# A change to a kernel

A Trainium2 kernel in raw Bass. Each change is traced through the code before it is run; then its result is given, and at the end why.

## The inputs

From the reference program:

~~~python
kernel_name = 'mk_cond_resid_d1_seqx_r2_cf21ce'
_drawn_inputs = setup_inputs
def setup_inputs(seed: int=0):
    np.random.seed(seed)
    _w = jnp.asarray
    def _rec_inputs():
        import jax
        import jax.numpy as jnp
        _rk = jax.random.key(seed)
        x = -0.0003929 + 0.9999 * jax.random.normal(jax.random.fold_in(_rk, 1), (32, 512, 512), jnp.float32)
        _lenS = 512 - jax.random.randint(jax.random.fold_in(_rk, 7), (32,), 0, max(1, 512 // 4) + 1, jnp.int32)
        _lenS2 = 512 - jax.random.randint(jax.random.fold_in(_rk, 8), (32,), 0, max(1, 512 // 4) + 1, jnp.int32)
        fside_Bx1x1024x16_0 = 0.00222621 + 0.99962 * jax.random.normal(jax.random.fold_in(_rk, 11), (32, 1, 512, 16), jnp.float32)
        cond_1024 = -0.00745576 + 0.997402 * jax.random.normal(jax.random.fold_in(_rk, 12), (32, 512), jnp.float32)
        return (x, fside_Bx1x1024x16_0, cond_1024)
    x, fside_Bx1x1024x16_0, cond_1024 = _rec_inputs()
    def _L0_cond_setup():
        import jax, jax.numpy as jnp
        import numpy as np
        B, F_, IN, OUT, R = (32, 256, 512, 512, 16)
        key = jax.random.key(seed)
        ks = jax.random.split(key, 6)
        x = jax.random.normal(ks[0], (B, F_, IN), dtype=jnp.float32)
        u = jax.random.normal(ks[1], (B, 1, OUT, R), dtype=jnp.float32)
        v = jax.random.normal(ks[2], (B, 1, IN, R), dtype=jnp.float32)
        b = jax.random.normal(ks[3], (B, 1, OUT), dtype=jnp.float32)
        lim = 1.0 / np.sqrt(IN)
        W = jax.random.uniform(ks[4], (OUT, IN), minval=-lim, maxval=lim, dtype=jnp.float32)
        fc_bias = jax.random.uniform(ks[5], (OUT,), minval=-lim, maxval=lim, dtype=jnp.float32)
        return {'x': x, 'u': u, 'v': v, 'b': b, 'W': W, 'fc_bias': fc_bias}
    _L0_cond_all = _L0_cond_setup()
    _L0_cond_in = {k: v for k, v in _L0_cond_all.items() if k in ('W', 'fc_bias')}
    del _L0_cond_all
    return {'x': x, 'fside_Bx1x1024x16_0': fside_Bx1x1024x16_0, 'cond_1024': cond_1024, 'L0_cond_W': _L0_cond_in['W'], 'L0_cond_fc_bias': _L0_cond_in['fc_bias']}
def setup_inputs(seed=0):
    import zlib
    import numpy as np
    out = dict(_drawn_inputs(seed))
    spreads = {}
    factors = {'fside_Bx1x1024x16_0': 8.0, 'L0_cond_fc_bias': 3.98}
    for name, (base, spread) in spreads.items():
        noise = np.random.default_rng([zlib.crc32(name.encode()), seed]).standard_normal(out[name].shape)
        drawn = base * np.exp(spread * noise) if base else spread * noise
        out[name] = jnp.asarray(drawn.astype(out[name].dtype))
    for name, factor in factors.items():
        out[name] = (out[name] * factor).astype(out[name].dtype)
    return out
~~~

## The kernel

This version passes the check below.

~~~python
from contextlib import ExitStack
import concourse.bass as bass
from concourse import mybir
P = 128
def cond_residual_kernel(nc, x_t, w_t, factors, cond, fc_bias, out_t):
    fp32 = mybir.dt.float32
    fp32r = mybir.dt.float32r
    ALU = mybir.AluOpType
    ACT = mybir.ActivationFunctionType
    BATCHES, FEATURES, ROWS = x_t.shape
    CHUNKS = FEATURES // P
    UNROLL = 4
    GROUPS = BATCHES // UNROLL
    RANK = factors.shape[0] // UNROLL
    UPDATE_SCALE = 1.0 / (FEATURES * RANK)
    X_SLOTS = UNROLL
    SLOTS = 2
    STACK = 4
    STACK_DMAS = 5
    HALF = CHUNKS // 2
    ctx = ExitStack()
    with ctx:
        def sb(name, shape, dt):
            return ctx.enter_context(nc.sbuf_tensor(name, shape, dt))
        def ps(name, shape, dt):
            return ctx.enter_context(nc.psum_tensor(name, shape, dt))
        def sem(name):
            return ctx.enter_context(nc.semaphore(name))
        base_w = sb("base_w", [P, CHUNKS, FEATURES], fp32)
        full_w = sb("full_w", [P, CHUNKS, FEATURES], fp32)
        w_high = [sb(f"w_high{s}", [P, CHUNKS, FEATURES], fp32r) for s in range(SLOTS)]
        w_low = [sb(f"w_low{s}", [P, CHUNKS, FEATURES], fp32r) for s in range(SLOTS)]
        x_in = [sb(f"x_in{s}", [P, CHUNKS, ROWS], fp32) for s in range(X_SLOTS)]
        x_high = [sb(f"x_high{s}", [P, CHUNKS, ROWS], fp32r) for s in range(SLOTS)]
        x_low = [sb(f"x_low{s}", [P, CHUNKS, ROWS], fp32r) for s in range(SLOTS)]
        result = [sb(f"result{s}", [P, CHUNKS, ROWS], fp32) for s in range(SLOTS)]
        f_first = sb("f_first", [RANK, FEATURES], fp32)
        f_parts = sb("f_parts", [UNROLL * RANK, GROUPS, 3, FEATURES], fp32)
        f_stack = [sb(f"f_stack{s}", [STACK * RANK, 2, FEATURES], fp32r) for s in range(SLOTS)]
        cond_sb = sb("cond_sb", [P, BATCHES, CHUNKS], fp32)
        fc_sb = sb("fc_sb", [P, CHUNKS], fp32)
        bias = sb("bias", [P, BATCHES * CHUNKS], fp32)
        update = ps("update", [P, CHUNKS, FEATURES], fp32)
        y = [ps(f"y{m}", [P, ROWS], fp32) for m in range(CHUNKS)]
        f_first_loaded = sem("f_first_loaded")
        f_loaded = [sem("f_loaded_group0"), sem("f_loaded_rest")]
        bias_loaded = sem("bias_loaded")
        w_loaded = [sem(f"w_loaded{c}") for c in range(CHUNKS)]
        x_first_loaded = [sem(f"x_first_loaded{c}") for c in range(CHUNKS)]
        x_loaded = [sem(f"x_loaded{s}") for s in range(X_SLOTS)]
        f_high_ready = sem("f_high_ready")
        f_low_ready = sem("f_low_ready")
        stacked = [sem(f"stacked{s}") for s in range(SLOTS)]
        bias_ready = sem("bias_ready")
        update_ready = sem("update_ready")
        full_w_ready = sem("full_w_ready")
        w_high_ready = sem("w_high_ready")
        w_low_ready = sem("w_low_ready")
        x_high_ready = sem("x_high_ready")
        x_low_ready = sem("x_low_ready")
        y_ready = sem("y_ready")
        gelu_ready = sem("gelu_ready")
        result_ready = sem("result_ready")
        stored = [sem(f"stored{s}") for s in range(SLOTS)]
        def made(b):
            return CHUNKS + b
        def batch_chunks(dram, b, chunks):
            return dram[bass.ds(b, 1)].rearrange("a (p c) f -> p (a c) f", c=CHUNKS)[:, chunks, :]
        def groups(engine, step):
            for j in range(UNROLL):
                step(0, j)
            with engine.Fori(1, GROUPS - 1) as t:
                for j in range(UNROLL):
                    step(t, j)
            for j in range(UNROLL):
                step(GROUPS - 1, j)
        def is_first(t, j):
            return isinstance(t, int) and t == 0 and j == 0
        def is_last(t, j):
            return isinstance(t, int) and t == GROUPS - 1 and j == UNROLL - 1
        def next_batch(t, j):
            return t + (j + 1) // UNROLL, (j + 1) % UNROLL
        block = ctx.enter_context(nc.Block())
        @block.sync
        def _(sp):
            def load_x(t, j):
                sp.dma_start(x_in[j][:, :, :],
                             batch_chunks(x_t, UNROLL * t + j, slice(0, CHUNKS))).then_inc(x_loaded[j], 16)
            def stack_factors(t, j):
                parts = f_parts[j * RANK:(j + 1) * RANK, bass.ds(t, 1), :, :].rearrange("r a h i -> r (a h) i")
                slot = j % SLOTS
                high, low = parts[:, 0:1, :], parts[:, 1:2, :]
                for g, sides, pair in ((0, slice(0, 2), high.to_broadcast([RANK, 2, FEATURES])),
                                       (1, slice(0, 2), parts[:, 0:2, :]),
                                       (2, slice(0, 1), low), (2, slice(1, 2), high),
                                       (3, slice(0, 2), low.to_broadcast([RANK, 2, FEATURES]))):
                    sp.dma_start(f_stack[slot][g * RANK:(g + 1) * RANK, sides, :].bitcast(fp32),
                                 pair).then_inc(stacked[slot], 16)
            sp.dma_start(f_first[:, :], factors[0:RANK, 0, :]).then_inc(f_first_loaded, 16)
            for c in range(CHUNKS):
                sp.dma_start(base_w[:, c, :], w_t[:, c, :]).then_inc(w_loaded[c], 16)
                sp.dma_start(x_in[0][:, c, :],
                             x_t[0].rearrange("(p c) f -> p c f", c=CHUNKS)[:, c, :]).then_inc(x_first_loaded[c], 16)
                if c == 1:
                    sp.dma_start(f_parts[:, 0, 2, :], factors[:, 0, :]).then_inc(f_loaded[0], 16)
            sp.dma_start(cond_sb[:, :, :], cond).then_inc(bias_loaded, 16)
            sp.dma_start(fc_sb[:, :], fc_bias).then_inc(bias_loaded, 16)
            load_x(0, 1)
            sp.wait_ge(f_low_ready, 1)
            stack_factors(0, 1)
            stack_factors(0, 2)
            sp.dma_start(f_parts[:, 1:GROUPS, 2, :], factors[:, 1:GROUPS, :]).then_inc(f_loaded[1], 16)
            for j in range(2, X_SLOTS):
                load_x(0, j)
            def step(t, j):
                b = UNROLL * t + j
                last_group = isinstance(t, int) and t == GROUPS - 1
                if not (last_group and j >= UNROLL - 3):
                    t3, j3 = t + (j + 3) // UNROLL, (j + 3) % UNROLL
                    sp.wait_ge(update_ready, made(b + 1))
                    stack_factors(t3, j3)
                for h in range(2):
                    sp.wait_ge(result_ready, 2 * b + h + 1)
                    half = slice(h * HALF, (h + 1) * HALF)
                    sp.dma_start(batch_chunks(out_t, b, half),
                                 result[j % SLOTS][:, half, :]).then_inc(stored[j % SLOTS], 16)
                if j == 0 and not last_group:
                    sp.wait_ge(f_low_ready, t + 2)
                if not last_group:
                    load_x(t + 1, j)
            groups(sp, step)
            for s in range(SLOTS):
                sp.wait_ge(stored[s], 2 * 16 * BATCHES // SLOTS)
        @block.scalar
        def _(act):
            def split_factors(t):
                act.wait_ge(f_loaded[0 if isinstance(t, int) and t == 0 else 1], 16)
                nc.scalar.activation(f_parts[:, bass.ds(t, 1), 0, :].bitcast(fp32r),
                                     f_parts[:, bass.ds(t, 1), 2, :], ACT.Copy).then_inc(f_high_ready, 1)
            def split_x(t, j):
                act.wait_ge(x_loaded[j], 16 * (t + 1) if j else 16 * t)
                b = UNROLL * t + j
                if not (isinstance(t, int) and b < SLOTS):
                    act.wait_ge(y_ready, CHUNKS * (b - 1))
                nc.scalar.activation(x_high[j % SLOTS][:, :, :], x_in[j][:, :, :],
                                     ACT.Copy).then_inc(x_high_ready, 1)
            def split_w(t, j):
                act.wait_ge(full_w_ready, made(UNROLL * t + j))
                nc.scalar.activation(w_high[j % SLOTS][:, :, :], full_w[:, :, :],
                                     ACT.Copy).then_inc(w_high_ready, 1)
            for c in range(CHUNKS):
                act.wait_ge(x_first_loaded[c], 16)
                nc.scalar.activation(x_high[0][:, c, :], x_in[0][:, c, :], ACT.Copy).then_inc(x_high_ready, 1)
                act.wait_ge(full_w_ready, c + 1)
                nc.scalar.activation(w_high[0][:, c, :], full_w[:, c, :], ACT.Copy).then_inc(w_high_ready, 1)
                if c == 1:
                    split_factors(0)
            act.wait_ge(bias_ready, 1)
            def step(t, j):
                b = UNROLL * t + j
                last_group = isinstance(t, int) and t == GROUPS - 1
                tn, jn = next_batch(t, j)
                if not is_last(t, j):
                    split_x(tn, jn)
                if j == 0 and not last_group:
                    split_factors(t + 1)
                for m in range(CHUNKS):
                    act.wait_ge(y_ready, CHUNKS * b + m + 1)
                    if m == 0 and not (isinstance(t, int) and b < SLOTS):
                        act.wait_ge(stored[j % SLOTS], 2 * 16 * (UNROLL // SLOTS * t + j // SLOTS))
                    nc.scalar.activation(result[j % SLOTS][:, m, :], y[m][:, :], ACT.Gelu,
                                         bias=bias[:, bass.ds(b * CHUNKS + m, 1)]).then_inc(gelu_ready, 1)
                    if m == 0 and not is_last(t, j):
                        split_w(tn, jn)
            groups(act, step)
        @block.vector
        def _(dve):
            def low_part(out, whole, high, ready):
                nc.vector.tensor_tensor(out, whole, high.bitcast(fp32), ALU.subtract).then_inc(ready, 1)
            def full_weights(chunks):
                nc.vector.scalar_tensor_tensor(full_w[:, chunks, :], update[:, chunks, :], UPDATE_SCALE,
                                               base_w[:, chunks, :], ALU.mult, ALU.add).then_inc(full_w_ready, 1)
            def low_factors(t):
                dve.wait_ge(f_high_ready, t + 1)
                low_part(f_parts[:, bass.ds(t, 1), 1, :].bitcast(fp32r), f_parts[:, bass.ds(t, 1), 2, :],
                         f_parts[:, bass.ds(t, 1), 0, :], f_low_ready)
            for c in range(CHUNKS):
                one = slice(c, c + 1)
                dve.wait_ge(update_ready, c + 1)
                dve.wait_ge(w_loaded[c], 16)
                full_weights(one)
                dve.wait_ge(x_high_ready, c + 1)
                low_part(x_low[0][:, one, :], x_in[0][:, one, :], x_high[0][:, one, :], x_low_ready)
                dve.wait_ge(w_high_ready, c + 1)
                low_part(w_low[0][:, one, :], full_w[:, one, :], w_high[0][:, one, :], w_low_ready)
                if c == 1:
                    low_factors(0)
            dve.wait_ge(bias_loaded, 2 * 16)
            nc.vector.tensor_tensor(bias[:, :].rearrange("p (b m) -> p b m", m=CHUNKS), cond_sb[:, :, :],
                                    fc_sb[:, :].rearrange("p (a m) -> p a m", a=1)
                                    .to_broadcast([P, BATCHES, CHUNKS]), ALU.add).then_inc(bias_ready, 1)
            def add_x(t, j, h):
                dve.wait_ge(gelu_ready, CHUNKS * (UNROLL * t + j) + (h + 1) * HALF)
                part = result[j % SLOTS][:, h * HALF:(h + 1) * HALF, :]
                nc.vector.tensor_tensor(part, part, x_in[j][:, h * HALF:(h + 1) * HALF, :],
                                        ALU.add).then_inc(result_ready, 1)
            def step(t, j):
                b = UNROLL * t + j
                tn, jn = next_batch(t, j)
                slot = jn % SLOTS
                if not is_last(t, j):
                    dve.wait_ge(update_ready, made(b + 1))
                    dve.wait_ge(w_high_ready, made(b))
                    dve.wait_ge(w_low_ready, made(b))
                    full_weights(slice(0, CHUNKS))
                if not is_first(t, j):
                    tp, jp = (t, j - 1) if j else (t - 1, UNROLL - 1)
                    add_x(tp, jp, 1)
                if not is_last(t, j):
                    dve.wait_ge(x_high_ready, made(b + 1))
                    low_part(x_low[slot][:, :, :], x_in[jn][:, :, :], x_high[slot][:, :, :], x_low_ready)
                    dve.wait_ge(w_high_ready, made(b + 1))
                    low_part(w_low[slot][:, :, :], full_w[:, :, :], w_high[slot][:, :, :], w_low_ready)
                if j == 0 and not (isinstance(t, int) and t == GROUPS - 1):
                    low_factors(t + 1)
                add_x(t, j, 0)
            groups(dve, step)
            add_x(GROUPS - 1, UNROLL - 1, 1)
        @block.tensor
        def _(pe):
            def products(slot, m, c):
                cols = slice(m * P, (m + 1) * P)
                nc.tensor.matmul(y[m][:, :], w_high[slot][:, c, cols], x_high[slot][:, c, :],
                                 start=(c == 0), stop=False)
                nc.tensor.matmul(y[m][:, :], w_high[slot][:, c, cols], x_low[slot][:, c, :],
                                 start=False, stop=False)
                mm = nc.tensor.matmul(y[m][:, :], w_low[slot][:, c, cols], x_high[slot][:, c, :],
                                      start=False, stop=(c == CHUNKS - 1))
                if c == CHUNKS - 1:
                    mm.then_inc(y_ready, 1)
            def first_update(c):
                nc.tensor.matmul(update[:, c, :], f_first[:, c * P:(c + 1) * P], f_first[:, :],
                                 start=True, stop=True).then_inc(update_ready, 1)
            def rank_update(t, j):
                slot = j % SLOTS
                b = UNROLL * t + j
                uses = UNROLL // SLOTS * t + (j // SLOTS + 1 if slot else j // SLOTS)
                pe.wait_ge(stacked[slot], 16 * STACK_DMAS * uses)
                pe.wait_ge(full_w_ready, made(b - 1))
                for c in range(CHUNKS):
                    mm = nc.tensor.matmul(update[:, c, :], f_stack[slot][:, 0, c * P:(c + 1) * P],
                                          f_stack[slot][:, 1, :], start=True, stop=True)
                mm.then_inc(update_ready, 1)
            pe.wait_ge(f_first_loaded, 16)
            first_update(0)
            first_update(1)
            for c in range(CHUNKS):
                if c == 2:
                    rank_update(0, 1)
                pe.wait_ge(x_low_ready, c + 1)
                pe.wait_ge(w_low_ready, c + 1)
                for m in range(CHUNKS):
                    products(0, m, c)
                if c < 2:
                    first_update(c + 2)
            def step(t, j):
                b = UNROLL * t + j
                slot = j % SLOTS
                if is_first(t, j):
                    return
                if not is_last(t, j):
                    rank_update(*next_batch(t, j))
                pe.wait_ge(x_low_ready, made(b))
                pe.wait_ge(w_low_ready, made(b))
                for m in range(CHUNKS):
                    pe.wait_ge(gelu_ready, CHUNKS * (b - 1) + m + 1)
                    for c in range(CHUNKS):
                        products(slot, m, c)
            groups(pe, step)
def kernel(x, fside_Bx1x1024x16_0, cond_1024, L0_cond_W, L0_cond_fc_bias):
    import numpy as np
    import concourse.bacc as bacc
    from concourse import mybir as _mybir
    from concourse.bass_utils import run_bass_kernel_spmd
    x = np.asarray(x)
    batches, rows, features = x.shape
    chunks = features // P
    rank = fside_Bx1x1024x16_0.shape[-1]
    x_t = np.ascontiguousarray(x.transpose(0, 2, 1))
    w_t = np.ascontiguousarray(np.asarray(L0_cond_W).reshape(P, chunks, P, chunks).transpose(2, 3, 1, 0)
                               .reshape(P, chunks, features))
    factors = np.asarray(fside_Bx1x1024x16_0).reshape(batches // 4, 4, P, chunks, rank)
    factors = np.ascontiguousarray(factors.transpose(1, 4, 0, 3, 2).reshape(4 * rank, batches // 4, features))
    cond = np.ascontiguousarray(np.asarray(cond_1024).reshape(batches, P, chunks).transpose(1, 0, 2))
    fc_bias = np.ascontiguousarray(np.asarray(L0_cond_fc_bias).reshape(P, chunks))
    nc = bacc.Bacc("TRN2", target_bir_lowering=False, num_devices=1)
    arrays = {"x_t": x_t, "w_t": w_t, "factors": factors, "cond": cond, "fc_bias": fc_bias}
    args = [nc.dram_tensor(name, a.shape, _mybir.dt.from_np(a.dtype), kind="ExternalInput").ap()
            for name, a in arrays.items()]
    out_t = nc.dram_tensor("out_t", x_t.shape, _mybir.dt.float32, kind="ExternalOutput").ap()
    cond_residual_kernel(nc, *args, out_t)
    got = run_bass_kernel_spmd(nc, [arrays], core_ids=[0])
    return np.ascontiguousarray(got.results[0]["out_t"].transpose(0, 2, 1))
~~~

## The check

Each version is built for the chip and then run in the instruction-level simulator with its race detector on. The run must end, and the outputs must be finite and agree with the reference within bounds. A version can fail by a data race, a semaphore race, a deadlock, NaN or inf, wrong values, a read of memory that it has not written, or a refusal by the build. The simulator fills memory that was never written with NaN and refuses most reads of bytes that still belong to an earlier tile.

## Change 1, to the kernel above

~~~diff
--- before.py
+++ after.py
@@ -18,6 +18,8 @@
     STACK = 4
     STACK_DMAS = 5
     HALF = CHUNKS // 2
+    PIECEWISE = 2
+    WARM_UPS = 12
     ctx = ExitStack()
     with ctx:
         def sb(name, shape, dt):
@@ -36,10 +38,12 @@
         result = [sb(f"result{s}", [P, CHUNKS, ROWS], fp32) for s in range(SLOTS)]
         f_first = sb("f_first", [RANK, FEATURES], fp32)
         f_parts = sb("f_parts", [UNROLL * RANK, GROUPS, 3, FEATURES], fp32)
-        f_stack = [sb(f"f_stack{s}", [STACK * RANK, 2, FEATURES], fp32r) for s in range(SLOTS)]
+        f_stack = [sb(f"f_stack{s}", [P, 2, FEATURES], fp32r) for s in range(SLOTS)]
         cond_sb = sb("cond_sb", [P, BATCHES, CHUNKS], fp32)
         fc_sb = sb("fc_sb", [P, CHUNKS], fp32)
         bias = sb("bias", [P, BATCHES * CHUNKS], fp32)
+        idle = sb("idle", [P, ROWS], mybir.dt.bfloat16)
+        idle_gelu = sb("idle_gelu", [P, 1], fp32)
         update = ps("update", [P, CHUNKS, FEATURES], fp32)
         y = [ps(f"y{m}", [P, ROWS], fp32) for m in range(CHUNKS)]
         f_first_loaded = sem("f_first_loaded")
@@ -52,6 +56,8 @@
         f_low_ready = sem("f_low_ready")
         stacked = [sem(f"stacked{s}") for s in range(SLOTS)]
         bias_ready = sem("bias_ready")
+        idle_zeroed = sem("idle_zeroed")
+        stack_zeroed = sem("stack_zeroed")
         update_ready = sem("update_ready")
         full_w_ready = sem("full_w_ready")
         w_high_ready = sem("w_high_ready")
@@ -63,7 +69,11 @@
         result_ready = sem("result_ready")
         stored = [sem(f"stored{s}") for s in range(SLOTS)]
         def made(b):
-            return CHUNKS + b
+            if isinstance(b, int) and b < PIECEWISE:
+                return CHUNKS * (b + 1)
+            return CHUNKS * PIECEWISE + b - (PIECEWISE - 1)
+        def piecewise(t, j):
+            return isinstance(t, int) and UNROLL * t + j < PIECEWISE
         def batch_chunks(dram, b, chunks):
             return dram[bass.ds(b, 1)].rearrange("a (p c) f -> p (a c) f", c=CHUNKS)[:, chunks, :]
         def groups(engine, step):
@@ -96,16 +106,18 @@
                                        (3, slice(0, 2), low.to_broadcast([RANK, 2, FEATURES]))):
                     sp.dma_start(f_stack[slot][g * RANK:(g + 1) * RANK, sides, :].bitcast(fp32),
                                  pair).then_inc(stacked[slot], 16)
-            sp.dma_start(f_first[:, :], factors[0:RANK, 0, :]).then_inc(f_first_loaded, 16)
             for c in range(CHUNKS):
                 sp.dma_start(base_w[:, c, :], w_t[:, c, :]).then_inc(w_loaded[c], 16)
+                if c == 0:
+                    sp.dma_start(f_first[:, :], factors[0:RANK, 0, :]).then_inc(f_first_loaded, 16)
                 sp.dma_start(x_in[0][:, c, :],
                              x_t[0].rearrange("(p c) f -> p c f", c=CHUNKS)[:, c, :]).then_inc(x_first_loaded[c], 16)
                 if c == 1:
                     sp.dma_start(f_parts[:, 0, 2, :], factors[:, 0, :]).then_inc(f_loaded[0], 16)
+            load_x(0, 1)
             sp.dma_start(cond_sb[:, :, :], cond).then_inc(bias_loaded, 16)
             sp.dma_start(fc_sb[:, :], fc_bias).then_inc(bias_loaded, 16)
-            load_x(0, 1)
+            sp.wait_ge(stack_zeroed, SLOTS)
             sp.wait_ge(f_low_ready, 1)
             stack_factors(0, 1)
             stack_factors(0, 2)
@@ -119,18 +131,20 @@
                     t3, j3 = t + (j + 3) // UNROLL, (j + 3) % UNROLL
                     sp.wait_ge(update_ready, made(b + 1))
                     stack_factors(t3, j3)
-                for h in range(2):
-                    sp.wait_ge(result_ready, 2 * b + h + 1)
-                    half = slice(h * HALF, (h + 1) * HALF)
-                    sp.dma_start(batch_chunks(out_t, b, half),
-                                 result[j % SLOTS][:, half, :]).then_inc(stored[j % SLOTS], 16)
+                parts = [slice(0, HALF), slice(HALF, CHUNKS)]
+                if is_last(t, j):
+                    parts[1:] = [slice(m, m + 1) for m in range(HALF, CHUNKS)]
+                for n, part in enumerate(parts):
+                    sp.wait_ge(result_ready, 2 * b + n + 1)
+                    sp.dma_start(batch_chunks(out_t, b, part),
+                                 result[j % SLOTS][:, part, :]).then_inc(stored[j % SLOTS], 16)
                 if j == 0 and not last_group:
                     sp.wait_ge(f_low_ready, t + 2)
                 if not last_group:
                     load_x(t + 1, j)
             groups(sp, step)
-            for s in range(SLOTS):
-                sp.wait_ge(stored[s], 2 * 16 * BATCHES // SLOTS)
+            sp.wait_ge(stored[0], 2 * 16 * BATCHES // SLOTS)
+            sp.wait_ge(stored[1], 2 * 16 * BATCHES // SLOTS + 16 * (HALF - 1))
         @block.scalar
         def _(act):
             def split_factors(t):
@@ -148,11 +162,18 @@
                 act.wait_ge(full_w_ready, made(UNROLL * t + j))
                 nc.scalar.activation(w_high[j % SLOTS][:, :, :], full_w[:, :, :],
                                      ACT.Copy).then_inc(w_high_ready, 1)
-            for c in range(CHUNKS):
-                act.wait_ge(x_first_loaded[c], 16)
-                nc.scalar.activation(x_high[0][:, c, :], x_in[0][:, c, :], ACT.Copy).then_inc(x_high_ready, 1)
-                act.wait_ge(full_w_ready, c + 1)
-                nc.scalar.activation(w_high[0][:, c, :], full_w[:, c, :], ACT.Copy).then_inc(w_high_ready, 1)
+            def high_pieces(b, c):
+                if b == 0:
+                    act.wait_ge(x_first_loaded[c], 16)
+                else:
+                    act.wait_ge(x_loaded[b], 16)
+                nc.scalar.activation(x_high[b][:, c, :], x_in[b][:, c, :], ACT.Copy).then_inc(x_high_ready, 1)
+                act.wait_ge(full_w_ready, CHUNKS * b + c + 1)
+                nc.scalar.activation(w_high[b][:, c, :], full_w[:, c, :], ACT.Copy).then_inc(w_high_ready, 1)
+            act.wait_ge(idle_zeroed, 1)
+            nc.scalar.activation(idle_gelu[:, :], idle[:, 0:1], ACT.Gelu)
+            for c in range(CHUNKS):
+                high_pieces(0, c)
                 if c == 1:
                     split_factors(0)
             act.wait_ge(bias_ready, 1)
@@ -160,8 +181,13 @@
                 b = UNROLL * t + j
                 last_group = isinstance(t, int) and t == GROUPS - 1
                 tn, jn = next_batch(t, j)
-                if not is_last(t, j):
+                if piecewise(tn, jn):
+                    for c in range(CHUNKS):
+                        high_pieces(b + 1, c)
+                elif not is_last(t, j):
                     split_x(tn, jn)
+                    if piecewise(t, j):
+                        split_w(tn, jn)
                 if j == 0 and not last_group:
                     split_factors(t + 1)
                 for m in range(CHUNKS):
@@ -170,7 +196,7 @@
                         act.wait_ge(stored[j % SLOTS], 2 * 16 * (UNROLL // SLOTS * t + j // SLOTS))
                     nc.scalar.activation(result[j % SLOTS][:, m, :], y[m][:, :], ACT.Gelu,
                                          bias=bias[:, bass.ds(b * CHUNKS + m, 1)]).then_inc(gelu_ready, 1)
-                    if m == 0 and not is_last(t, j):
+                    if m == 0 and not is_last(t, j) and not piecewise(t, j):
                         split_w(tn, jn)
             groups(act, step)
         @block.vector
@@ -184,60 +210,89 @@
                 dve.wait_ge(f_high_ready, t + 1)
                 low_part(f_parts[:, bass.ds(t, 1), 1, :].bitcast(fp32r), f_parts[:, bass.ds(t, 1), 2, :],
                          f_parts[:, bass.ds(t, 1), 0, :], f_low_ready)
-            for c in range(CHUNKS):
-                one = slice(c, c + 1)
-                dve.wait_ge(update_ready, c + 1)
-                dve.wait_ge(w_loaded[c], 16)
+            def pieces(b, c):
+                n, one = CHUNKS * b + c + 1, slice(c, c + 1)
+                dve.wait_ge(update_ready, n)
+                if b == 0:
+                    dve.wait_ge(w_loaded[c], 16)
+                else:
+                    dve.wait_ge(w_high_ready, n - CHUNKS)
+                    dve.wait_ge(w_low_ready, n - CHUNKS)
                 full_weights(one)
-                dve.wait_ge(x_high_ready, c + 1)
-                low_part(x_low[0][:, one, :], x_in[0][:, one, :], x_high[0][:, one, :], x_low_ready)
-                dve.wait_ge(w_high_ready, c + 1)
-                low_part(w_low[0][:, one, :], full_w[:, one, :], w_high[0][:, one, :], w_low_ready)
+                dve.wait_ge(x_high_ready, n)
+                low_part(x_low[b][:, one, :], x_in[b][:, one, :], x_high[b][:, one, :], x_low_ready)
+                dve.wait_ge(w_high_ready, n)
+                low_part(w_low[b][:, one, :], full_w[:, one, :], w_high[b][:, one, :], w_low_ready)
+            for c in range(CHUNKS):
+                pieces(0, c)
                 if c == 1:
                     low_factors(0)
             dve.wait_ge(bias_loaded, 2 * 16)
             nc.vector.tensor_tensor(bias[:, :].rearrange("p (b m) -> p b m", m=CHUNKS), cond_sb[:, :, :],
                                     fc_sb[:, :].rearrange("p (a m) -> p a m", a=1)
                                     .to_broadcast([P, BATCHES, CHUNKS]), ALU.add).then_inc(bias_ready, 1)
-            def add_x(t, j, h):
-                dve.wait_ge(gelu_ready, CHUNKS * (UNROLL * t + j) + (h + 1) * HALF)
-                part = result[j % SLOTS][:, h * HALF:(h + 1) * HALF, :]
-                nc.vector.tensor_tensor(part, part, x_in[j][:, h * HALF:(h + 1) * HALF, :],
-                                        ALU.add).then_inc(result_ready, 1)
+            def add_x(t, j, chunks):
+                dve.wait_ge(gelu_ready, CHUNKS * (UNROLL * t + j) + chunks.stop)
+                part = result[j % SLOTS][:, chunks, :]
+                nc.vector.tensor_tensor(part, part, x_in[j][:, chunks, :], ALU.add).then_inc(result_ready, 1)
             def step(t, j):
                 b = UNROLL * t + j
                 tn, jn = next_batch(t, j)
                 slot = jn % SLOTS
-                if not is_last(t, j):
+                if piecewise(tn, jn):
+                    for c in range(CHUNKS):
+                        pieces(b + 1, c)
+                elif not is_last(t, j):
                     dve.wait_ge(update_ready, made(b + 1))
                     dve.wait_ge(w_high_ready, made(b))
                     dve.wait_ge(w_low_ready, made(b))
                     full_weights(slice(0, CHUNKS))
                 if not is_first(t, j):
                     tp, jp = (t, j - 1) if j else (t - 1, UNROLL - 1)
-                    add_x(tp, jp, 1)
-                if not is_last(t, j):
+                    add_x(tp, jp, slice(HALF, CHUNKS))
+                if not is_last(t, j) and not piecewise(tn, jn):
                     dve.wait_ge(x_high_ready, made(b + 1))
                     low_part(x_low[slot][:, :, :], x_in[jn][:, :, :], x_high[slot][:, :, :], x_low_ready)
                     dve.wait_ge(w_high_ready, made(b + 1))
                     low_part(w_low[slot][:, :, :], full_w[:, :, :], w_high[slot][:, :, :], w_low_ready)
                 if j == 0 and not (isinstance(t, int) and t == GROUPS - 1):
                     low_factors(t + 1)
-                add_x(t, j, 0)
+                add_x(t, j, slice(0, HALF))
             groups(dve, step)
-            add_x(GROUPS - 1, UNROLL - 1, 1)
+            for m in range(HALF, CHUNKS):
+                add_x(GROUPS - 1, UNROLL - 1, slice(m, m + 1))
+        @block.gpsimd
+        def _(pool):
+            nc.gpsimd.memset(idle[:, :], 0.0).then_inc(idle_zeroed, 1)
+            for s in range(SLOTS):
+                nc.gpsimd.memset(f_stack[s][STACK * RANK:P, :, :].bitcast(fp32), 0.0).then_inc(stack_zeroed, 1)
         @block.tensor
         def _(pe):
-            def products(slot, m, c):
-                cols = slice(m * P, (m + 1) * P)
-                nc.tensor.matmul(y[m][:, :], w_high[slot][:, c, cols], x_high[slot][:, c, :],
+            def high_high(slot, m, c):
+                nc.tensor.matmul(y[m][:, :], w_high[slot][:, c, m * P:(m + 1) * P], x_high[slot][:, c, :],
                                  start=(c == 0), stop=False)
-                nc.tensor.matmul(y[m][:, :], w_high[slot][:, c, cols], x_low[slot][:, c, :],
+            def high_low(slot, m, c):
+                nc.tensor.matmul(y[m][:, :], w_high[slot][:, c, m * P:(m + 1) * P], x_low[slot][:, c, :],
                                  start=False, stop=False)
-                mm = nc.tensor.matmul(y[m][:, :], w_low[slot][:, c, cols], x_high[slot][:, c, :],
+            def low_high(slot, m, c):
+                mm = nc.tensor.matmul(y[m][:, :], w_low[slot][:, c, m * P:(m + 1) * P], x_high[slot][:, c, :],
                                       start=False, stop=(c == CHUNKS - 1))
                 if c == CHUNKS - 1:
                     mm.then_inc(y_ready, 1)
+            def piece(b, c):
+                n = CHUNKS * b + c + 1
+                pe.wait_ge(x_high_ready, n)
+                pe.wait_ge(w_high_ready, n)
+                for m in range(CHUNKS):
+                    if b > 0 and c == 0:
+                        pe.wait_ge(gelu_ready, CHUNKS * (b - 1) + m + 1)
+                    high_high(b, m, c)
+                pe.wait_ge(x_low_ready, n)
+                for m in range(CHUNKS):
+                    high_low(b, m, c)
+                pe.wait_ge(w_low_ready, n)
+                for m in range(CHUNKS):
+                    low_high(b, m, c)
             def first_update(c):
                 nc.tensor.matmul(update[:, c, :], f_first[:, c * P:(c + 1) * P], f_first[:, :],
                                  start=True, stop=True).then_inc(update_ready, 1)
@@ -246,23 +301,24 @@
                 b = UNROLL * t + j
                 uses = UNROLL // SLOTS * t + (j // SLOTS + 1 if slot else j // SLOTS)
                 pe.wait_ge(stacked[slot], 16 * STACK_DMAS * uses)
+                if piecewise(t, j):
+                    pe.wait_ge(stack_zeroed, SLOTS)
                 pe.wait_ge(full_w_ready, made(b - 1))
                 for c in range(CHUNKS):
                     mm = nc.tensor.matmul(update[:, c, :], f_stack[slot][:, 0, c * P:(c + 1) * P],
                                           f_stack[slot][:, 1, :], start=True, stop=True)
-                mm.then_inc(update_ready, 1)
+                    if piecewise(t, j) or c == CHUNKS - 1:
+                        mm.then_inc(update_ready, 1)
+            pe.wait_ge(idle_zeroed, 1)
+            for _ in range(WARM_UPS):
+                nc.tensor.matmul(y[0][:, :], idle[:, 0:P], idle[:, :], start=True, stop=True)
             pe.wait_ge(f_first_loaded, 16)
-            first_update(0)
-            first_update(1)
-            for c in range(CHUNKS):
-                if c == 2:
+            for c in range(CHUNKS):
+                first_update(c)
+            for c in range(CHUNKS):
+                if c == CHUNKS - 1:
                     rank_update(0, 1)
-                pe.wait_ge(x_low_ready, c + 1)
-                pe.wait_ge(w_low_ready, c + 1)
-                for m in range(CHUNKS):
-                    products(0, m, c)
-                if c < 2:
-                    first_update(c + 2)
+                piece(0, c)
             def step(t, j):
                 b = UNROLL * t + j
                 slot = j % SLOTS
@@ -270,12 +326,18 @@
                     return
                 if not is_last(t, j):
                     rank_update(*next_batch(t, j))
+                if piecewise(t, j):
+                    for c in range(CHUNKS):
+                        piece(b, c)
+                    return
                 pe.wait_ge(x_low_ready, made(b))
                 pe.wait_ge(w_low_ready, made(b))
                 for m in range(CHUNKS):
                     pe.wait_ge(gelu_ready, CHUNKS * (b - 1) + m + 1)
                     for c in range(CHUNKS):
-                        products(slot, m, c)
+                        high_high(slot, m, c)
+                        high_low(slot, m, c)
+                        low_high(slot, m, c)
             groups(pe, step)
 def kernel(x, fside_Bx1x1024x16_0, cond_1024, L0_cond_W, L0_cond_fc_bias):
     import numpy as np
~~~

### Trace

1. Hunks in order. Constants: CHUNKS=4, RANK=16, GROUPS=8, HALF=2.
- `PIECEWISE = 2`, `WARM_UPS = 12`.
- `f_stack` grows from 64 to 128 partitions; new `idle` [128,512] bf16 and `idle_gelu`.
- New semaphores `idle_zeroed`, `stack_zeroed`.
- `made`: made(0)=4, made(1)=8, made(b)=b+7 otherwise.
- SP: loads reordered; wait on `stack_zeroed`; last batch stored in three parts; new final `stored` waits.
- ACT: `high_pieces` for batches 0 and 1; a dummy Gelu; `split_w` moved for step b=1, dropped for b=0.
- DVE: `pieces`; `add_x` by slice; three adds for batch 31.
- GpSimd: new block of three memsets.
- PE: `products` split in three; `piece`; warm-up matmuls into `y[0]`; four `first_update` up front; `rank_update(0, 1)` moved to c==3 and incrementing per chunk.

2. Space. Per partition: `base_w`, `full_w` 16 KiB; weights, x and result tiles 14×8=112 KiB; `f_first` 2; `f_parts` 48; `f_stack` 8 (unchanged per partition); `cond_sb`, `bias`, `fc_sb` about 1; `idle` 1. About 188 KiB, against about 208 usable. PSUM stays at 8 banks.

3. Counts. `update_ready`, `full_w_ready` and the four high/low semaphores get 4 increments for batch 0, 4 for batch 1, then one each: batch 2 gives 9=made(2), batch 31 gives 38=made(31). Inside `Fori`, t≥1, so b≥4 and b-1≥3; the register form b+7 is right for every call. `piecewise` is false there.

4. Stores. Slot 0: 16 batches×2×16=512. Slot 1: 512+16=528, and `16 * (HALF - 1)` is 16. Batch 31 waits for `result_ready` 63, 64, 65. DVE gives 62 with batch 30's second half, 63 with batch 31's first half, then 64 and 65 for chunks 2 and 3, behind `gelu_ready` 127 and 128. The counts meet.

5. Memsets. `f_stack[s][64:128]` is written as fp32 through a bitcast, in SBUF, from GpSimd, starting at partition 64. PE waits `stack_zeroed` 2 before `rank_update(0, 1)`, the first read of either slot, and every later update follows on PE. The stack DMAs fill partitions 0–63, both sides, so all 128 rows are written and the zero rows add nothing. Whether the build demands that an fp32r matmul operand be produced as fp32r, the Trainium skill does not say; this stays a refusal risk. The three memsets touch different tensors.

6. Warm-ups. `idle` is read by PE and ACT after `wait_ge(idle_zeroed, 1)`. The output is 512 fp32 columns, one bank. `high_high(0, 0, 0)` has `start=True` and overwrites `y[0]`; the Trainium skill, PSUM page, states that matmuls complete in program order. `idle_gelu` is never read. The Gelu's neighbour on ACT is a Copy on `x_in[0]`, sharing no bytes.

7. Prologue deadlock? PE issues four `first_update` (update_ready 4), each on its own bank. DVE `pieces(0, c)` needs those, `w_loaded[c]` and ACT's highs; ACT needs `full_w_ready` c+1. At c==3 PE waits `stacked[1]` 80 and `full_w_ready` 4. The stack needs `f_low_ready` 1, from `low_factors(0)` after `pieces(0, 1)`, which needs no later PE work. `full_w_ready` 4 also shows that DVE has finished reading all four update banks before the rewrite.

8. Batch 1 pieces. DVE `pieces(1, c)` waits `update_ready` 5+c, then `w_high_ready` and `w_low_ready` c+1, covering ACT's and DVE's own reads of `full_w[:, c]`. DVE reads update bank c while PE may write bank c+1: different banks. ACT `high_pieces(1, c)` waits `x_loaded[1]` 16 and `full_w_ready` 5+c; slot 1 has no earlier reader. ACT runs all four pieces before batch 0's Gelus, and PE `piece(1, 0)` waits `gelu_ready` 1..4. Do the pieces need PE work later than that? They need only `rank_update(0, 1)`, issued in the prologue. DVE's `add_x(0, 0, …)` comes after them. No cycle forms.

9. PE step b=1: `rank_update(0, 2)` waits `stacked[0]` 80 (uses=1) and `full_w_ready` made(1)=8; update_ready becomes 9. Could `stacked[1]` 80 be met by later DMAs? SP step 0 restacks slot 1 only after `update_ready` 8, which follows that wait and the last matmul of batch 1's update. SP step 1 restacks slot 0 after 9. Both are closed by `sp.wait_ge(update_ready, made(b + 1))`.

10. ACT step b=1: `split_x(0, 2)` waits `y_ready` 4 before overwriting `x_high[0]`. All four increments sit on `low_high` at c=3, the last PE reads of batch 0. DVE's reads of `x_high[0]`: PE `piece(0, c)` waits `x_low_ready` n, so `y_ready` 4 covers them. `split_w(0, 2)` then overwrites `w_high[0]`, after the same `y_ready` wait, with `w_low_ready` 4 behind it, and waits `full_w_ready` 9. DVE gives that at its step b=1 after update 9 and `w_high_ready`, `w_low_ready` 8, none needing batch 1's Gelus.

11. DVE step b=1 overwrites `x_low[0]` after `x_high_ready` 9 and `w_low[0]` after `w_high_ready` 9; both increments follow ACT's `y_ready` 4 wait. `add_x(0, 0, slice(2, 4))` needs `gelu_ready` 4, given in ACT step 0. Then `add_x(0, 1, slice(0, 2))` needs 6, from `y_ready` 5 and 6, which `piece(1, 3)` gives after `w_low_ready` 8.

12. Bank conflicts on `y`. In `piece`, y_ready for m fires on the last write to `y[m]`; later `low_high` go to other banks. Batch 1's first write to `y[m]` waits `gelu_ready` m+1. Batch 2 waits 4+m+1. Four groups interleave in four banks, each started once.

13. Step b=2. PE `rank_update(0, 3)`: `stacked[1]` 160, `full_w_ready` 9; products wait lows at 9, which imply highs at 9. ACT `split_x(0, 3)` waits `y_ready` 8; Gelu m=0 waits `y_ready` 9, `stored[0]` 32; `split_w` writes `w_high[1]` after `full_w_ready` 10. DVE needs update 10 and highs/lows 9 for that. Middle trip b=13: DVE waits update 21, weights 20; PE waits lows 20, gelu 49..52. Last, b=31: lows 38, no update.

14. `piece` drops the old low waits ahead of the first matmul; `high_high` reads only highs, under `x_high_ready` and `w_high_ready` n, which count one per chunk in ACT order. `x_loaded[1]` 16 is unambiguous, since its next load follows `result_ready` 4. `result[1]` chunks 2 and 3 of batch 31 are stored separately, each behind its own count.

15. No fault was found that is certain. The riskiest new access is the early `split_w(0, 2)` into `w_high[0]`, closed by `act.wait_ge(y_ready, CHUNKS * (b - 1))` in the preceding `split_x`. Next are the zero rows of `f_stack`, closed by `pe.wait_ge(stack_zeroed, SLOTS)`. The open risk is a build refusal over the fp32 memset feeding an fp32r matmul. The forecast is a pass.

Verdict before the run: it passes the check (chance of passing: 80 in 100).

### Result

The version failed with a data race.

~~~text
RaceCondition: Serialization hazard (Pool instruction with Q7 core 4 writing SBUF partitions 64-79 then Pool instruction with Q7 core 0 writing SBUF partitions 64-79): the earlier instruction is Pool instruction #5 and engine Pool is only synchronized with Pool instructions through #4 when the current instruction issues; two Q7 cores both reading, or both writing, the same 16 SBUF partitions at the same time can corrupt data and hang the Pool engine (seen on trn2 hardware). Make the Pool engine wait for the earlier instruction's completion before it issues the current one.
Earlier instruction:
I-990 :  PL Memset out=[dt.bfloat16@idle_set:[[512, 128], [1, 512]]] mode=Const constant=0  update:S[idle_zeroed]++1
Current instruction:
I-991 :  PL Memset out=[dt.float32@f_stack0_set+65536:[[1024, 64], [1, 1024]]] mode=Const constant=0  update:S[stack_zeroed]++1
~~~

## Trying a fix

The message pairs I-990, the memset of `idle`, with I-991, the memset of `f_stack0`. Q7 cores are counted from the operand's start partition, 16 partitions each. `idle[:, :]` starts at 0, so core 4 writes 64-79; `f_stack[s][STACK * RANK:P, :, :]` starts at 64, so core 0 writes 64-79. Step 5 found the tensors different, but the hazard is about partitions. Program order does not join the cores, and the new gpsimd block has no wait, so Pool instruction #5 may still run. The `f_stack` memset starting at 64 sets it off. A repair can make Pool wait for the `idle` memset's completion, which `idle_zeroed` already signals. One wait before the loop serves both later memsets; those two share start and extent, so each core keeps its own partitions.

~~~diff
--- before.py
+++ after.py
@@ -265,4 +265,5 @@
         def _(pool):
             nc.gpsimd.memset(idle[:, :], 0.0).then_inc(idle_zeroed, 1)
+            pool.wait_ge(idle_zeroed, 1)
             for s in range(SLOTS):
                 nc.gpsimd.memset(f_stack[s][STACK * RANK:P, :, :].bitcast(fp32), 0.0).then_inc(stack_zeroed, 1)
~~~

Pool issues the `f_stack` memsets only after the `idle` memset has completed, so cores 4 and 0 no longer meet on partitions 64-79. `idle_zeroed` gets exactly one increment, from an instruction already issued, so the wait cannot deadlock, and no space is added. The two remaining memsets map cores alike. The piecewise counts and final `stored` totals of 512 and 528 still meet; a hidden race in the long reordered prologue is the remaining risk. A pass is likely. Chance of passing: 89 in 100.

The patched version passed the check.

The pass confirms that one Pool wait removes the reported hazard and that no second fault was hidden behind it in the check; the patched version was not run on a chip. It cures the fault. It gives up only the overlap of the `idle` memset with the first `f_stack` memset. Zeroing all of `f_stack[s]` from partition 0 would also align the cores, and SP's wait on `stack_zeroed` would keep the stack DMAs behind the memsets; no run tested that.

## Why change 1 failed

The rule that decides the case comes from the message: two Q7 cores must not both write, or both read, the same 16 SBUF partitions at the same time, whichever tensors they touch. The Trainium skill, "GPSIMD Engine Reference", adds that consecutive Pool instructions are no barrier between the cores. Before the change there was no GpSimd block, so no Pool compute instruction stood in the printed kernel to meet another.

The trace in hindsight. Step 5 stopped short at "The three memsets touch different tensors." The sentence is true, but it does not make back-to-back Pool instructions independent. The skill's warning that the Q7 cores run ahead between Pool instructions should have kept this open as a race risk. The exact rule, overlap by partition rather than by byte, is taken from the message.

Step 15 therefore ranked another access first and called the zero rows closed. The refusal risk named in steps 5 and 15 did not occur: the failing version was built, and the patched version passes with the fp32 bitcast memset still on GpSimd. The space total of step 2 and the semaphore counts in steps 3, 4, 9, 13 and 14 recount correctly.

To carry over. When a change adds a GpSimd compute instruction, compare the start partitions and partition ranges of its operands with those of the earlier ones that may still run, not only their tensors. If two operands that are both read, or both written, overlap in partitions from different start partitions, and Pool does not wait for the earlier instruction's completion, treat it as a race. A read of bytes that another core wrote needs the same wait.
